# A change to a kernel

A Trainium2 kernel in raw Bass. Each change is traced through the code before it is run; then its result is given, and at the end why.

## The inputs

From the reference program:

~~~python
kernel_name = 'mk_flamingo_gated_d1_seqx_r4_5f5b74'
~~~

The reference program's inputs, by name, type and shape:

~~~text
x: float32 [4, 512, 512]
ctx_2048: float32 [4, 1024, 512]
g_xattn: float32 [1]
g_ffn: float32 [1]
L0_xattn_Wq: float32 [512, 512]
L0_xattn_bq: float32 [512]
L0_xattn_Wkv: float32 [512, 1024]
L0_xattn_bkv: float32 [1024]
L0_xattn_Wp: float32 [512, 512]
L0_xattn_bp: float32 [512]
L0_ffn_w1: float32 [2048, 512]
L0_ffn_b1: float32 [2048]
L0_ffn_ln_g: float32 [2048]
L0_ffn_ln_b: float32 [2048]
L0_ffn_w2: float32 [512, 2048]
L0_ffn_b2: float32 [512]
~~~

## The kernel

This version passes the check below. Parts that the changes do not touch are left out, as marked.

~~~python
from contextlib import ExitStack
import numpy as np
import concourse.bass as bass
from concourse import mybir
F32 = mybir.dt.float32
BF16 = mybir.dt.bfloat16
FP16 = mybir.dt.float16
U16 = mybir.dt.uint16
U8 = mybir.dt.uint8
ALU = mybir.AluOpType
ACT = mybir.ActivationFunctionType
AX_X = mybir.AxisListType.X
# ... lines 13 to 19 left out
KEYS = 4 * 1024
QT = ROWS // P
KT = KEYS // P
INNER = 2048
IT = INNER // P
# ... lines 25 to 42 left out
def live(g, total):
    return not isinstance(g, int) or 0 <= g < total
# ... lines 45 to 287 left out
                dve.wait_ge(w_summed, 2 * QT)
                dve.tensor_reduce(total[:, :], sums[:, :, :], AX_X, ALU.add).then_inc(total_ready, 1)
                dve.wait_ge(total_all_ready, 1)
                dve.tensor_scalar(kept["w_step"][:, :], total_all[:, :], 1.0 / (INNER * C), EPS, ALU.mult, ALU.max).then_inc(w_math, 1)
                dve.wait_ge(w_math, 1)
                dve.reciprocal(kept["w_scale"][:, :], kept["w_step"][:, :])
HEAD_AREA = (KEYS + ROWS) // 2
def key_area(area):
    return area[:, 0:KEYS // 2].bitcast(BF16)
def head_views(area):
    return (key_area(area)[0:3 * D, :], area[:, KEYS // 2:HEAD_AREA].bitcast(BF16)[0:3 * D, :])
IN_BUFS = 4
BLOCK = 512
KEY_BLOCKS = KEYS // BLOCK
def values_area(kept):
    return kept["w1T"][:, :, :].rearrange("p k n -> p (k n)").bitcast(F32)
def value_ints_area(kept):
    return kept["w2T"][:, 0:IT // 2, :].rearrange("p k c -> p (k c)")
def ctx_chunk_area(kept, slot):
    first = IT // 2 + 2 * slot
    return kept["w2T"][:, first:first + 2, :].rearrange("p k c -> p (k c)").bitcast(F32)
def tile_and_piece(t, g):
    ctx_tiles = t["ctx_2048"].rearrange("b (i p) c -> p (b i) c", p=P)
    w1_pieces = t["L0_ffn_w1"].rearrange("(i p) c -> p i c", p=P)
    w2_pieces = t["L0_ffn_w2"].rearrange("(i p) (j c) -> p i j c", p=P, c=C)
    piece = w2_pieces[:, g // 8, g % 8 // 2, :] if g % 2 else w1_pieces[:, g // 2, :]
    return ctx_tiles[:, g, :], piece
def key_part(tile, a):
    return tile[:, :].rearrange("p (h a d) -> p h a d", a=CT, d=D)[:, :, a, :]
def project_keys_values(nc, t, kept, wk, bk, wv, bp, gates, weights_in, gates_in, ctx_in, ctx_loaded, w_in, w_loaded, k_first, q_first):
    with ExitStack() as stack:
        c = Core(nc, stack, "kv")
        PART_BUFS = 4
        inT = [c.sb(f"inT{i}", [P, CT, BLOCK], F32) for i in range(2)]
        raw = [c.sb(f"raw{i}", [P, C], F32) for i in range(2)]
        norm = [c.sb(f"norm{i}", [P, C], F32) for i in range(2)]
        kq = [c.sb(f"kq{i}", [P, C], F32) for i in range(2)]
        rest = [c.sb(f"rest{i}", [P, C], F32) for i in range(2)]
        parts = [c.sb(f"parts{i}", [P, H * P], BF16) for i in range(PART_BUFS)]
        small = [c.sb(f"small{i}", [P, 3, H], F32) for i in range(2)]
        v_mag = c.sb("v_mag", [P, KEY_BLOCKS], F32)
        v_largest = c.sb("v_largest", [P, 1], F32)
        up_down = c.sb("up_down", [P, 2], F32)
        b1_rest = c.sb("b1_rest", [P, 3, IT], F32)
        b1_parts = c.sb("b1_parts", [P, 3, IT], BF16)
        TERN_BUFS = 4
        tern = [c.sb(f"tern{i}", [P, C], BF16) for i in range(TERN_BUFS)]
        XB_BUFS = 4
        xb = [c.sb(f"xb{i}", [P, C], F32) for i in range(XB_BUFS)]
        values = values_area(kept)
        ps_in = [c.ps(f"ps_in{i}", [P, CT, P], F32) for i in range(2)]
        ps_k = [c.ps(f"ps_k{i}", [P, C], F32) for i in range(2)]
        ps_v = c.ps("ps_v", [P, BLOCK], F32)
        k_stored = [c.sem(f"k_stored{i}") for i in range(PART_BUFS)]
        ctx_stored = [c.sem(f"ctx_stored{i}") for i in range(2)]
        tern_stored = [c.sem(f"tern_stored{i}") for i in range(TERN_BUFS)]
        ctx_turned = c.sem("ctx_turned")
        ctx_kept = c.sem("ctx_kept")
        k_ready = c.sem("k_ready")
        v_ready = c.sem("v_ready")
        v_kept = c.sem("v_kept")
        kv_math = c.sem("kv_math")
        hi_mid_ready = c.sem("hi_mid_ready")
        rest_low_ready = c.sem("rest_low_ready")
        rounded = c.sem("rounded")
        kq_ready = c.sem("kq_ready")
        w_upped = c.sem("w_upped")
        const = c.sem("const")
        tern_ready = c.sem("tern_ready")
        v_math = c.sem("v_math")
        b1_loaded = c.sem("b1_loaded")
        b1_math = c.sem("b1_math")
        b1_stored = c.sem("b1_stored")
        q_loaded = c.sem("q_loaded")
        xb_loaded = [c.sem(f"xb_loaded{i}") for i in range(XB_BUFS)]
        xb_stored = [c.sem(f"xb_stored{i}") for i in range(XB_BUFS)]
        xb_ready = c.sem("xb_ready")
        gates_ready = c.sem("gates_ready")
        gated_ready = c.sem("gated_ready")
        NPER = 5
        K_STORES = 2
        PER_BLOCK = BLOCK // P
        STEPS = KT + 5
        XB_LOAD, XB_ADD, XB_STORE = 2, 4, 6
# ... lines 372 to 379 stand in the diff
                def step(g):
                    n = g + IN_BUFS - 2
                    if live(n, KT) and live(n - IN_BUFS, KT):
                        ctx_tile, piece = tile_and_piece(t, n)
                        after(sp, ctx_turned, n - IN_BUFS + 1)
                        sp.dma_start(ctx_in[n % IN_BUFS][:, :], ctx_tile).then_inc(ctx_loaded[n % IN_BUFS], 16)
                        after(sp, tern_ready, n - IN_BUFS + 1)
                        sp.dma_start(w_in[n % IN_BUFS][:, :], piece).then_inc(w_loaded[n % IN_BUFS], 16)
                    m = g - 2
                    if live(m, KT):
                        sp.wait_ge(tern_ready, m + 1)
                        sp.dma_start(t["terns"][m, :, :], tern[m % TERN_BUFS][:, :]).then_inc(tern_stored[m % TERN_BUFS], 16)
                    i = row_tile(g, XB_LOAD)
                    if i is not None:
                        after(sp, xb_stored[i % XB_BUFS], 16 * (i // XB_BUFS))
                        sp.dma_start(xb[i % XB_BUFS][:, :], x_tiles[:, i, :]).then_inc(xb_loaded[i % XB_BUFS], 16)
                    i = row_tile(g, XB_STORE)
                    if i is not None:
                        sp.wait_ge(xb_ready, i + 1)
                        sp.dma_start(xb_tiles[:, i, :], xb[i % XB_BUFS][:, :]).then_inc(xb_stored[i % XB_BUFS], 16)
                    j = (g - 5) // PER_BLOCK
                    if g % PER_BLOCK == 1 and live(j, KEY_BLOCKS):
                        sp.wait_ge(ctx_kept, PER_BLOCK * (j + 1))
                        sp.dma_start(t["ctx_T"][j, :, :, :], inT[j % 2][:, :, :]).then_inc(ctx_stored[j % 2], 16)
                    n = g - 4
                    if live(n, KT):
                        b = n % PART_BUFS
                        sp.wait_ge(rest_low_ready, 2 * n + 2)
                        sp.dma_start_transpose(k_first[:, n * P:(n + 1) * P].rearrange("p (a q) -> p a q", a=1),
                                               parts[b][:, 0:P]).then_inc(k_stored[b], 16)
                        sp.dma_start(t["k_rows"][n * P:(n + 1) * P, :], parts[b][:, :]).then_inc(k_stored[b], 16)
                sp.dma_start(kept["bv"][:, :], t["L0_xattn_bkv"][C:2 * C].rearrange("(k p) -> p k", p=P),
                             allow_slow_non_contiguous=True).then_inc(gates_in, 16)
                for a in range(3):
                    sp.dma_start(q_first[a * D:(a + 1) * D, :], t["q_ints"][0, :, :]).then_inc(q_loaded, 16)
                for g in range(STEPS + 1):
                    step(g)
                for i in range(PART_BUFS):
                    sp.wait_ge(k_stored[i], 16 * K_STORES * KT // PART_BUFS)
                for i in range(2):
                    sp.wait_ge(ctx_stored[i], 16 * KEY_BLOCKS // 2)
                for i in range(TERN_BUFS):
                    sp.wait_ge(tern_stored[i], 16 * KT // TERN_BUFS)
                for i in range(XB_BUFS):
                    sp.wait_ge(xb_stored[i], 16 * QT // XB_BUFS)
                sp.wait_ge(q_loaded, 48)
            @block.tensor
            def _(pe):
                pe.wait_ge(weights_in, 48)
                def step(g):
                    if live(g, KT):
                        pe.wait_ge(ctx_loaded[g % IN_BUFS], 16 * (g // IN_BUFS + 1))
                        after(pe, ctx_kept, g - 1)
                        for k in range(CT):
                            last = pe.transpose(ps_in[g % 2][:, k, :], ctx_in[g % IN_BUFS][:, k * P:(k + 1) * P], kept["ident32"][:, :])
                        last.then_inc(ctx_turned, 1)
                    if live(g - 1, KT):
                        n = g - 1
                        turned = inT[n // PER_BLOCK % 2]
                        at = n % PER_BLOCK * P
                        pe.wait_ge(ctx_kept, n + 1)
                        after(pe, kv_math, NPER * (n - 2) + 1 if live(n - 2, KT) else 0)
                        for k in range(CT):
                            last = pe.matmul(ps_k[n % 2][:, :], turned[:, k, at:at + P], wk[:, k, :], start=(k == 0), stop=(k == CT - 1))
                        last.then_inc(k_ready, 1)
                    j, k = (g - 4) // PER_BLOCK, (g - 4) % PER_BLOCK
                    if live(j, KEY_BLOCKS):
                        if k == 0:
                            pe.wait_ge(ctx_kept, PER_BLOCK * (j + 1))
                            after(pe, v_kept, j)
                        last = pe.matmul(ps_v[:, :], wv[:, k, 0:P], inT[j % 2][:, k, :], start=(k == 0), stop=(k == CT - 1))
                        if k == CT - 1:
                            last.then_inc(v_ready, 1)
                for g in range(STEPS):
                    step(g)
            @block.scalar
            def _(act):
                act.wait_ge(const, 2 + PART_BUFS)
                act.wait_ge(gates_in, 64)
                def round_weights(m):
                    n = m % IN_BUFS
                    act.wait_ge(w_loaded[n], 16 * (m // IN_BUFS + 1))
                    act.activation(w_in[n][:, :], w_in[n][:, :], ACT.Identity,
                                   bias=up_down[:, 0:1], scale=kept["w_scale"][:, m % 2:m % 2 + 1]).then_inc(w_upped, 1)
                    act.wait_ge(w_upped, m + 1)
                    after(act, tern_stored[m % TERN_BUFS], 16 * (m // TERN_BUFS))
                    act.activation(tern[m % TERN_BUFS][:, :], w_in[n][:, :], ACT.Sign, bias=up_down[:, 1:2]).then_inc(tern_ready, 1)
                def keep_values(j):
                    act.wait_ge(v_ready, j + 1)
                    act.activation(values[:, j * BLOCK:(j + 1) * BLOCK], ps_v[:, :], ACT.Identity,
                                   bias=kept["bv"][:, 0:1], scale=1.0).then_inc(v_kept, 1)
                def step(g):
                    if g == 2:
# ... lines 473 to 479 stand in the diff
                        after(act, ctx_turned, g + 1)
                        if g % PER_BLOCK == 0 and n >= 2:
                            act.wait_ge(ctx_stored[n % 2], 16 * (n // 2))
                            act.wait_ge(v_ready, n - 1)
                        at = g % PER_BLOCK * P
                        act.copy(inT[n % 2][:, :, at:at + P], ps_in[g % 2][:, :, :]).then_inc(ctx_kept, 1)
                    n = g - 2
                    if live(n, KT):
# ... lines 488 to 493 stand in the diff
                        after(act, k_stored[n % PART_BUFS], 16 * K_STORES * (n // PART_BUFS))
                        act.copy(key_part(parts[n % PART_BUFS], 0), heads(kq[n % 2][:, :])).then_inc(hi_mid_ready, 1)
                    if live(g - 1, KT):
                        round_weights(g - 1)
                    if live(n, KT):
                        act.wait_ge(rest_low_ready, 2 * n + 1)
                        act.copy(key_part(parts[n % PART_BUFS], 1), heads(rest[n % 2][:, :])).then_inc(hi_mid_ready, 1)
                for g in range(STEPS):
                    step(g)
            @block.gpsimd
            def _(pool):
                def split_bias():
                    flat = t["L0_ffn_b1"].rearrange("(p f) -> p f", p=P)
                    pool.dma_start(b1_rest[:, 0, :], flat).then_inc(b1_loaded, 16)
                    pool.wait_ge(b1_loaded, 16)
                    for a in range(3):
                        after(pool, b1_math, 2 * a)
                        pool.tensor_copy(b1_parts[:, a, :], b1_rest[:, a, :]).then_inc(b1_math, 1)
                        if a < 2:
                            pool.wait_ge(b1_math, 2 * a + 1)
                            pool.tensor_tensor(b1_rest[:, a + 1, :], b1_rest[:, a, :], b1_parts[:, a, :], ALU.subtract).then_inc(b1_math, 1)
                    pool.wait_ge(b1_math, 5)
                    for a in range(3):
                        pool.dma_start(t["b1_rows"].rearrange("(a b) (p f) -> p a b f", b=3, p=P)[:, a, :, :], b1_parts[:, :, :]).then_inc(b1_stored, 16)
                split_bias()
                def step(g):
                    if g == 3:
                        pool.wait_ge(gates_ready, 1)
                        pool.tensor_scalar(bp[:, :], bp[:, :], kept["gate_tanh"][:, 0:1], 0.0, ALU.mult, ALU.add).then_inc(gated_ready, 1)
                    i = row_tile(g, XB_ADD)
                    if i is not None:
                        pool.wait_ge(gated_ready, 1)
                        pool.wait_ge(xb_loaded[i % XB_BUFS], 16 * (i // XB_BUFS + 1))
                        pool.tensor_tensor(xb[i % XB_BUFS][:, :], xb[i % XB_BUFS][:, :], bp[:, :], ALU.add).then_inc(xb_ready, 1)
                    n = g - 3
                    if live(n, KT):
                        tile = parts[n % PART_BUFS]
                        pool.wait_ge(hi_mid_ready, 2 * n + 1)
                        after(pool, rest_low_ready, 2 * n - 2)
                        pool.tensor_tensor(heads(rest[n % 2][:, :]), heads(kq[n % 2][:, :]), key_part(tile, 0), ALU.subtract).then_inc(rest_low_ready, 1)
                        pool.wait_ge(hi_mid_ready, 2 * n + 2)
                        pool.tensor_tensor(key_part(tile, 2), heads(rest[n % 2][:, :]), key_part(tile, 1), ALU.subtract).then_inc(rest_low_ready, 1)
                for g in range(STEPS):
                    step(g)
                pool.wait_ge(b1_stored, 48)
            @block.vector
            def _(dve):
                dve.memset(up_down[:, 0:1], ROUND).then_inc(const, 1)
                dve.memset(up_down[:, 1:2], -ROUND).then_inc(const, 1)
                for i in range(PART_BUFS):
                    dve.memset(parts[i][:, :], 0.0).then_inc(const, 1)
                dve.wait_ge(weights_in, 48)
                def largest_values(j):
                    dve.wait_ge(v_kept, j + 1)
                    dve.tensor_reduce(v_mag[:, j:j + 1], values[:, j * BLOCK:(j + 1) * BLOCK], AX_X, ALU.max,
                                      apply_absolute_value=True).then_inc(v_math, 1)
                def step(g):
                    if live(g - 1, KT):
                        r = (g - 1) % 2
                        done = NPER * (g - 1)
                        dve.wait_ge(k_ready, g)
                        after(dve, kq_ready, g - 2)
                        after(dve, kv_math, done)
                        dve.tensor_tensor(raw[r][:, :], ps_k[r][:, :], bk[:, :], ALU.add).then_inc(kv_math, 1)
                        dve.wait_ge(kv_math, done + 1)
                        dve.tensor_reduce(small[r][:, 0, :], heads(raw[r][:, :]), AX_X, ALU.max,
                                          apply_absolute_value=True).then_inc(kv_math, 1)
                        dve.wait_ge(kv_math, done + 2)
                        dve.tensor_scalar(small[r][:, 1, :], small[r][:, 0, :], 1.0 / 127.0, 1e-8, ALU.mult, ALU.max).then_inc(kv_math, 1)
                        dve.wait_ge(kv_math, done + 3)
                        dve.reciprocal(small[r][:, 2, :], small[r][:, 1, :]).then_inc(kv_math, 1)
                        dve.wait_ge(kv_math, done + 4)
                        dve.tensor_tensor(heads(norm[r][:, :]), heads(raw[r][:, :]), per_head(small[r][:, 2, :]), ALU.mult).then_inc(kv_math, 1)
                    n = g - 2
                    if live(n, KT):
                        dve.wait_ge(rounded, n + 1)
                        after(dve, rest_low_ready, 2 * n - 3)
# ... lines 571 to 580 stand in the diff
                dve.tensor_scalar(kept["w2_step"][:, :], kept["w_part"][:, 1:2], kept["gate_tanh"][:, 1:2], None, ALU.mult)
                dve.wait_ge(v_math, KEY_BLOCKS)
                dve.tensor_reduce(v_largest[:, :], v_mag[:, :], AX_X, ALU.max).then_inc(v_math, 1)
                dve.wait_ge(v_math, KEY_BLOCKS + 1)
                dve.tensor_scalar(kept["sv"][:, 0:1], v_largest[:, :], 1.0 / 127.0, 1e-8, ALU.mult, ALU.max).then_inc(v_math, 1)
                dve.wait_ge(v_math, KEY_BLOCKS + 2)
                dve.reciprocal(kept["v_inv"][:, 0:1], kept["sv"][:, 0:1])
def flat(tensor):
    return tensor[:, :, :].rearrange("p a b -> p (a b)")
def by_tile(ap):
    return ap.rearrange("p (k q) -> p k q", q=P)
def attend_and_finish(nc, t, kept, o_sum, den, wp, bp, head_area, stored):
    with ExitStack() as stack:
        c = Core(nc, stack, "att")
        S_BUFS = 3
        R_BUFS = 2
        T_BUFS = 2
        C_BUFS = 4
        PIECES = 2
        HALF = KT // 2
        head_areas = [head_area, c.sb("head_area", [P, HEAD_AREA], F32)]
        k_head = [head_views(area)[0] for area in head_areas]
        q_head = [head_views(area)[1] for area in head_areas]
        v_head = [c.sb(f"v_head{i}", [P, KT * D], BF16) for i in range(2)]
        scaled = [c.sb(f"scaled{i}", [P, KEYS], F32) for i in range(S_BUFS)]
        pairs = [c.sb(f"pairs{i}", [P, KEYS // 2], U16) for i in range(R_BUFS)]
        pairsT = [c.sb(f"pairsT{i}", [P, HALF, P], U16) for i in range(T_BUFS)]
        probsT = [c.sb(f"probsT{i}", [P, KT, P], BF16) for i in range(C_BUFS)]
        low = [c.sb(f"low{i}", [P, NCH], F32) for i in range(S_BUFS)]
        values = values_area(kept)
        value_ints = value_ints_area(kept)
        RING = 4
        ctx_chunk = [ctx_chunk_area(kept, i) for i in range(RING)]
        v_largest = c.sb("v_largest", [P, 1], F32)
        round_up = c.sb("round_up", [P, 1], F32)
        low_row = c.sb("low_row", [P, 1], F32)
        bias_row = c.sb("bias_row", [P, S_BUFS], F32)
        scores = [c.ps(f"scores{i}", [P, WIDEST], F32) for i in range(2)]
        ps_o = c.ps("ps_o", [P, C], F32)
        ps_v = c.ps("ps_v", [P, BLOCK], F32)
        kq_loaded = [c.sem(f"kq_loaded{i}") for i in range(2)]
        v_turned = [c.sem(f"v_turned{i}") for i in range(2)]
        chunk_loaded = [c.sem(f"chunk_loaded{i}") for i in range(RING)]
        chunk_done = c.sem("chunk_done")
        block_kept = c.sem("block_kept")
        scale_math = c.sem("scale_math")
        const = c.sem("const")
        w_turned = c.sem("w_turned")
        scores_ready = c.sem("scores_ready")
        scaled_ready = c.sem("scaled_ready")
        v_upped = c.sem("v_upped")
        ints_ready = c.sem("ints_ready")
        low_ready = c.sem("low_ready")
        row_ready = c.sem("row_ready")
        pairs_ready = c.sem("pairs_ready")
        pairs_turned = [c.sem(f"pairs_turned{i}") for i in range(T_BUFS)]
        probs_ready = c.sem("probs_ready")
        pv_ready = c.sem("pv_ready")
        o_kept = c.sem("o_kept")
        K_AT, Q_AT = (1, 4, 7, 10), (2, 5, 8)
        KQ_LOADS = 16 * (len(K_AT) + len(Q_AT))
        K_PIECE = KEYS // len(K_AT)
        GROUP_UNITS, GROUPS = 4 * QT, CT
        BLOCK_UNITS, FIRST_CHUNK, LOAD_AHEAD = CT + 1, 4, 6
        QUARTER = KEYS // 4
        SCALE_AT, INTS_AT, TURN_AT = 46, 46, 9
        CHUNKS = KEY_BLOCKS * CT
        W1_AT, W2_HIGH_AT, W2_LOW_AT = 190, 222, 238
        C_LAG, V_FIRST = 2, 2
        V_LAG, O_LAG = 5, 4
        UNROLL = 2 * QT
        WP_AT, WP_SCALE = 196, (206, 208, 210, 212)
        EARLY_LOADS, EARLY_TILES = (242, 243), 4
        EARLY_PE = {(247, 0): (0, None), (248, 0): (0, 0), (248, 2): (0, 1), (249, 0): (0, 2), (249, 2): (0, 3),
                    (250, 2): (1, None), (252, 0): (1, 0), (252, 2): (1, 1), (253, 0): (1, 2), (253, 2): (1, 3)}
        def chunk_of(g):
            n = g % GROUP_UNITS - FIRST_CHUNK
            j, k = n // BLOCK_UNITS, n % BLOCK_UNITS
            group = g // GROUP_UNITS + 1
            return (group, j, k) if group < GROUPS and 0 <= j < KEY_BLOCKS and k < CT else None
        def chunk_index(group, j, k):
            return (group - 1) * CHUNKS + j * CT + k
        def block_index(group, j):
            return (group - 1) * KEY_BLOCKS + j
# ... lines 665 to 780 left out
        with nc.Block() as block:
            @block.sync
            def _(sp):
# ... lines 784 to 811 left out
                w2_high = [n for n in range(1, KT, 2) if n // 2 % 4 >= 2]
                w2_low = [n for n in range(1, KT, 2) if n // 2 % 4 < 2]
# ... lines 814 to 848 left out
                sp.wait_ge(w_turned, 16 * KT)
# ... lines 850 to 869 left out
            def _(pe):
# ... lines 871 to 881 left out
                def weigh(r):
# ... lines 883 to 887 left out
                    for k in range(KT):
                        last = pe.matmul(ps_o[:, 0:D], probsT[r % C_BUFS][:, k, :],
                                         v_head[h % 2][:, k * D:(k + 1) * D], start=(k == 0), stop=(k == KT - 1))
# ... lines 891 to 898 left out
                def project(i, first=0, stop=CT):
                    if first == 0:
# ... lines 901 to 904 left out
                    for k in range(first, stop):
# ... lines 906 to 1003 left out
            def _(act):
                def keep_values(group, j):
                    act.wait_ge(chunk_done, chunk_index(group, j, CT - 1) + 1)
                    if j == 0:
                        act.wait_ge(ints_ready, 4 * group)
                    act.activation(values[:, j * BLOCK:(j + 1) * BLOCK], ps_v[:, :], ACT.Identity,
                                   bias=kept["bv"][:, group:group + 1], scale=1.0).then_inc(block_kept, 1)
# ... lines 1011 to 1076 left out
                for g in range(UNITS):
# ... lines 1078 to 1080 left out
                    if chunk_of(g) and chunk_of(g)[2] == CT - 1:
                        keep_values(*chunk_of(g)[0:2])
# ... lines 1083 to 1278 left out
            def _(dve):
# ... lines 1280 to 1328 left out
                def step_rows(first, stop, order, rms_done):
                    done = PER_2 * order
                    part = [row_2[:, n, first:stop] for n in range(4)]
                    dve.wait_ge(rms_ready, rms_done)
                    dve.wait_ge(y_max_ready, stop)
                    dve.tensor_tensor(part[0], y_max[:, first:stop], rms[:, first:stop], ALU.mult).then_inc(row_2_math, 1)
# ... lines 1335 to 1338 left out
                    dve.tensor_scalar(step_2[:, first:stop], part[1], w2_step[:, 0:1], None, ALU.mult).then_inc(row_2_math, 1)
                    dve.wait_ge(row_2_math, done + 4)
                    dve.scalar_tensor_tensor(part[3], part[2], 127.0, rms[:, first:stop], ALU.mult, ALU.mult).then_inc(row_2_math, 1)
# ... lines 1342 to 1363 left out
                def invert_steps(first, stop):
                    steps = den[:, :].rearrange("p (h i) -> p h i", i=QT)[:, :, first:stop]
                    done = 0 if first == 0 else 2
# ... lines 1367 to 1440 left out
def gated_layer(nc, x, ctx_2048, g_xattn, g_ffn, L0_xattn_Wq, L0_xattn_bq, L0_xattn_Wkv, L0_xattn_bkv, L0_xattn_Wp, L0_xattn_bp,
                L0_ffn_w1, L0_ffn_b1, L0_ffn_ln_g, L0_ffn_ln_b, L0_ffn_w2, L0_ffn_b2, out):
    t = {
# ... lines 1444 to 1451 left out
        "ctx_T": nc.dram_tensor("ctx_T", (KEY_BLOCKS, P, CT, BLOCK), F32, kind="Internal").ap(),
        "xb": nc.dram_tensor("xb", (4, 512, C), F32, kind="Internal").ap(),
        "terns": nc.dram_tensor("terns", (KT, P, C), BF16, kind="Internal").ap(),
    }
    with ExitStack() as stack:
# ... lines 1457 to 1465 left out
        first = Core(nc, head_stack, "first")
        head_area = first.sb("head_area", [P, HEAD_AREA], F32)
# ... lines 1468 to 1513 left out
~~~

## The check

Each version is built for the chip and then run in the instruction-level simulator with its race detector on. The run must end, and the outputs must be finite and agree with the reference within bounds. A version can fail by a data race, a semaphore race, a deadlock, NaN or inf, wrong values, a read of memory that it has not written, or a refusal by the build. The simulator fills memory that was never written with NaN and refuses most reads of bytes that still belong to an earlier tile.

## Change 1, to the kernel above

~~~diff
--- before.py
+++ after.py
@@ -372,8 +372,7 @@
         x_tiles = t["x"].rearrange("b (i p) c -> p (b i) c", p=P)
         xb_tiles = t["xb"].rearrange("b (i p) c -> p (b i) c", p=P)
         def row_tile(g, first):
-            i = (g - first) // 2
-            return i if (g - first) % 2 == 0 and 0 <= i < QT else None
+            return g - first if 0 <= g - first < QT else None
         with nc.Block() as block:
             @block.sync
             def _(sp):
@@ -473,7 +472,7 @@
                         act.wait_ge(gates_in, 64)
                         act.activation(kept["gate_tanh"][:, :], gates[:, :], ACT.Tanh).then_inc(gates_ready, 1)
                     j = (g - 8) // PER_BLOCK
-                    if g % PER_BLOCK == 0 and live(j, KEY_BLOCKS):
+                    if g % PER_BLOCK == 0 and live(j, KEY_BLOCKS - 1):
                         keep_values(j)
                     if live(g, KT):
                         n = g // PER_BLOCK
@@ -488,6 +487,8 @@
                         act.wait_ge(kv_math, NPER * (n + 1))
                         act.activation(norm[n % 2][:, :], norm[n % 2][:, :], ACT.Identity,
                                        bias=up_down[:, 0:1]).then_inc(rounded, 1)
+                    if g == KT + 1:
+                        keep_values(KEY_BLOCKS - 1)
                     n = g - 3
                     if live(n, KT):
                         act.wait_ge(kq_ready, n + 1)
@@ -571,10 +572,11 @@
                         dve.scalar_tensor_tensor(heads(kq[n % 2][:, :]), heads(norm[n % 2][:, :]), -ROUND, per_head(small[n % 2][:, 1, :]),
                                                  ALU.add, ALU.mult).then_inc(kq_ready, 1)
                     j = (g - 9) // PER_BLOCK
-                    if g % PER_BLOCK == 1 and live(j, KEY_BLOCKS):
+                    if g % PER_BLOCK == 1 and live(j, KEY_BLOCKS - 1):
                         largest_values(j)
-                for g in range(STEPS + 1):
+                for g in range(STEPS - 2):
                     step(g)
+                largest_values(KEY_BLOCKS - 1)
                 dve.wait_ge(gates_ready, 1)
                 dve.tensor_scalar(kept["w_part"][:, :], kept["w_step"][:, :], 1.0 / 127.0, None, ALU.mult).then_inc(gates_ready, 1)
                 dve.wait_ge(gates_ready, 2)
~~~

### Trace

1. The hunks, in diff order.
 - `row_tile(g, first)`: one x tile per step instead of one every second step. It moves the loads (first 2), pool adds (4) and stores (6), and touches `xb[0..3]`, `xb_loaded`, `xb_ready`, `xb_stored`.
 - ACT `keep_values(j)` is limited to j < 7.
 - ACT `keep_values(7)` is issued at g == KT + 1 = 33; it touches `ps_v`, `values[:, 3584:4096]`, `v_ready`, `v_kept`.
 - DVE `largest_values(j)` is limited to j < 7; the loop becomes `range(STEPS - 2)`, then `largest_values(7)`; it touches `v_mag`, `v_math`.

2. Constants. KEYS = 4096, so KT = 32, BLOCK = 512, KEY_BLOCKS = 8, PER_BLOCK = 4, STEPS = 37. `xb` in DRAM is (4, 512, C), viewed as 16 tiles of 128 rows, so QT = 16. The old store of tile 15 fell at g = 36, inside `range(STEPS + 1)`, which agrees.

3. New row schedule: load i at g = i + 2 (2..17), add i at g = i + 4 (4..19), store i at g = i + 6 (6..21). All 16 tiles are still covered on each engine: sync runs g to 37 and pool to 36.

4. Does slot reuse in `xb` still work on the sync queue? The load does `after(sp, xb_stored[i % XB_BUFS], 16 * (i // XB_BUFS))`. For i = 0..3 the threshold is 0. For i = 4, at g = 6, slot 0 and threshold 16.
 The only increments of `xb_stored[0]` come from the store `.then_inc(xb_stored[i % XB_BUFS], 16)`. The first such store is tile 0, at g - 6 = 0, so g = 6.

5. The order inside `step(6)` on sync: the `row_tile(g, XB_LOAD)` block stands first, the `row_tile(g, XB_STORE)` block after it. The wait for `xb_stored[0] >= 16` therefore precedes the issue of the only DMA that can raise that semaphore from 0 to 16. Semaphore waits for a DMA sit on the issuing sequencer, before dispatch, as the Trainium skill's DMA page says, so nothing later in the sync stream can be issued past it.

6. Was the old spacing different? Load 4 stood at g = 10 and store 0 at g = 6, four steps earlier. In general load i stood at 2i + 2 and store i - 4 at 2i - 2. The new schedule puts both at i + 2, with the load first. The old distance closed the cycle that is now open.

7. Could `after` be something other than a blocking wait? Its body is in left-out lines. Its other uses, such as `after(sp, ctx_turned, n - IN_BUFS + 1)` before overwriting `ctx_in`, and `after(pe, kv_math, ... else 0)`, only make sense as a wait skipped at zero. With 16 it waits. Could another engine store tile 0? Pool only adds to it and raises `xb_ready`; no printed DMA other than sync's increments `xb_stored`.

8. Effects: sync stops in step 6 after issuing context tile 8 and the store of `terns[4]`. Context tile 9 (loaded at g = 7) never arrives, so PE stops at `ctx_loaded[1] >= 48` for g = 9, and ACT, DVE and pool follow.

9. Remaining place, ACT `keep_values(7)` at g = 33. It waits `v_ready >= 8`. PE raises the eighth at (g - 4) = 31, g = 35. PE needs for that `ctx_kept >= 32` (ACT g = 31) and `v_kept >= 7`, from `keep_values(6)` at g = 32. Its projections end at g = 32 with n = 31, needing `kv_math >= 146`, from DVE work on n = 29. ACT's `kq_ready` waits for n = 30 and 31 come later and are not needed by PE. No cycle here.

10. DVE: g now ends at 34. The last `g - 1` work is g = 32, the last `n = g - 2` work is g = 33 with `rounded >= 32`, issued by ACT before `keep_values(7)`. `largest_values(6)` falls at g = 33, and `largest_values(7)` follows the loop with `v_kept >= 8`. `v_math` still reaches 8 before `dve.wait_ge(v_math, KEY_BLOCKS)`. Nothing is dropped or doubled.

11. Pool's add 0 at g = 4 waits `gated_ready`, issued at g = 3 in the same stream; its input `gates_ready` comes from ACT at g = 2. That part holds.

12. Weighing: the value and maximum moves are sound. The row schedule makes sync wait on its own later store in step 6, on every schedule. The forecast is a deadlock, met before any output could be compared.

Verdict before the run: it deadlocks (chance of passing: 2 in 100).

### Result

The version deadlocked.

~~~text
DeadlockException: Deadlock detected!
simulate(): machine quiescent with 9 timeline(s) still parked — deadlock:
  Core 0: SP waits for an instruction of its own.
  Core 0: SP is stuck at I-1171 (DMACopy, kernel.py:394): kv_xb_stored0 (Sem170) is 0 and must be >= 16. SP I-1173 (DMACopy, kernel.py:398) would add 16, but comes 1 instruction after this wait, on the same engine; 3 more instructions would add to it.
  Core 0: DVE is stuck at I-2744 (EventSemaphore, just before kernel.py:558): kv_k_ready (Sem150) is 8 and must be >= 9. PE I-1611 (Matmult, kernel.py:442) would add 1, but comes 9 instructions after I-1601, where PE is stuck; 23 more instructions would add to it.
  Core 0: PL is stuck at I-2451 (TensorTensor, kernel.py:528): kv_xb_loaded0 (Sem166) is 16 and must be >= 32. SP I-1171 (DMACopy, kernel.py:394) would add 16, but SP is stuck at it; 2 more instructions would add to it.
  Core 0: PE is stuck at I-1601 (EventSemaphore, just before kernel.py:433): kv_weights_ctx_loaded1 (Sem104) is 32 and must be >= 48. SP I-1178 (DMACopy, kernel.py:384) would add 16, but comes 4 instructions after I-1171, where SP is stuck; 5 more instructions would add to it.
  Core 0: ACT is stuck at I-2024 (TensorCopy, kernel.py:501): kv_rest_low_ready (Sem155) is 10 and must be >= 11. PL I-2454 (Tensor
~~~

## Trying a fix

Steps 4 to 6 found it: line 394 is the load of tile 4, whose wait for `kv_xb_stored0` to reach 16 stands one instruction before the store of tile 0 at line 398, both in sync's step 6. The store must be issued one step earlier.

~~~diff
--- before.py
+++ after.py
@@ -369,5 +369,5 @@
         PER_BLOCK = BLOCK // P
         STEPS = KT + 5
-        XB_LOAD, XB_ADD, XB_STORE = 2, 4, 6
+        XB_LOAD, XB_ADD, XB_STORE = 2, 4, 5
         x_tiles = t["x"].rearrange("b (i p) c -> p (b i) c", p=P)
         xb_tiles = t["xb"].rearrange("b (i p) c -> p (b i) c", p=P)
~~~

Store i now falls at step i + 5 and load i + 4 at i + 6, so every slot wait follows its store. The store waits for pool's add at step i + 4, which sync's own `rest_low_ready` wait in step i + 5 already needs, so no new cycle appears. All 16 tiles remain covered and each slot still ends at 64. The moved `keep_values(7)` and the shortened DVE loop, recounted, also hold; a fault in left-out lines is the remaining risk. Chance of passing: 93 in 100.

The patched version passed the check.

The run confirms that a store offset of 5 ends the wait on SP's own later store; it was not run on a chip. The patch cures the fault and keeps the change. The cause's "must be issued one step earlier" is too strong: `XB_LOAD` at 3, or the store block above the load block, also puts the store first by the printed lines. Given up is one step between add and store. No run tested the other hunks alone.

## Why change 1 failed

A wait must not stand, on one in-order stream, ahead of an increment that it needs. The rule comes from the code and the message. Before the change, two steps per tile kept each store four steps ahead of the load that reuses its slot, so the block order inside `step` did not matter. A chip would hang too, by the Trainium skill's page on DMA: the issuing sequencer waits before dispatch. That is not run.

The trace in hindsight. The trace's forecast was right, and steps 4 and 5 decided it. The last sentence of step 6 has the cycle the wrong way round: the old distance kept it open, and the new spacing closes it. Step 8 is partly false: after PE stops, "ACT, DVE and pool follow". Only DVE follows PE, at `k_ready` 8 of 9. Pool waits directly on SP's load of tile 4, `xb_loaded[0]` 16 of 32, and ACT waits on pool at `rest_low_ready` 10 of 11. Its PE figure, `ctx_loaded[1] >= 48`, matches the message.

Step 7 inferred the left-out body of `after`; the message settles that it blocks at 16. Steps 9 and 10 cleared the moved `keep_values` and `largest_values`. The patched version keeps both unchanged and passes the check.

To carry over. When a change tightens the issue spacing of a load/store ring on one queue, compute for the first reused slot the step of the load and of the store that frees it. If the store falls in a later step, the load waits on a store behind it. If both fall in the same step, check which block stands first.
